# A change to a kernel

A Trainium2 kernel in raw Bass. Each change is traced through the code before it is run; then its result is given, and at the end why.

## The inputs

From the reference program:

~~~python
kernel_name = 'mk_decoder_preln_d1_seqx_r8_d85b9a'
~~~

The reference program's inputs, by name, type and shape:

~~~text
x: float32 [16, 56, 128]
ctx_1024: float32 [16, 1500, 128]
fside_BxS2_0: float32 [16, 1500]
L0_attn_qkv_w: float32 [384, 128]
L0_attn_qkv_b: float32 [384]
L0_attn_proj_w: float32 [128, 128]
L0_attn_proj_b: float32 [128]
L0_xattn_Wq: float32 [128, 128]
L0_xattn_Wk: float32 [128, 128]
L0_xattn_Wv: float32 [128, 128]
L0_xattn_Wo: float32 [128, 128]
L0_ffn_Wg: float32 [128, 32]
L0_ffn_W1: float32 [32, 128, 64]
L0_ffn_W2: float32 [32, 64, 128]
L0_ffn_W3: float32 [32, 128, 64]
L0_ffn_Ws1: float32 [128, 128]
L0_ffn_Ws2: float32 [128, 128]
L0_ffn_Ws3: float32 [128, 128]
~~~

## The kernel

This version passes the check below. Parts that the changes do not touch are left out, as marked.

~~~python
from contextlib import ExitStack
import numpy as np
import concourse.bass as bass
from concourse import mybir
from concourse.alu_op_type import AluOpType as ALU
F32 = mybir.dt.float32
F16 = mybir.dt.float16
U32 = mybir.dt.uint32
ACT = mybir.ActivationFunctionType
AX = mybir.AxisListType
B, S, D, H = 16, 56, 128, 16
HD = D // H
NKEY, KT = 1500, 12
KP = NKEY // KT
T = B * S
TT = T // 128
G = 4
HG = H // G
BIG = 32768.0
TWO_BIGS = float(np.array([BIG, BIG], np.float16).view(np.float32)[0])
SQ = float(HD) ** 0.5
SCALE = 1.0 / SQ
VW = H * (HD + 1)
NE, TOPK, HE = 32, 4, 64
CAP = 4 * T * TOPK // NE
NP = NE // 2
NW = 4
CH = NKEY // 3
ROUNDS = 6
ND = KT // 2
MAXROW = 127
HI_ROW, LO_ROW = 3, 7
# ... lines 33 to 40 stand in the diff
MISC = ["V0", "V1", "sel", "K0", "tr", "K1", "mt", "K2", "V2"]
SMALL = {2: "sel", 3: "tr", 4: "mt"}
# ... lines 43 to 51 left out
    return (prep_live if use[0] in "KV" else live)(r, c + OFFSET[use[0]]) or tail(r, c, use) is not None
# ... lines 53 to 58 left out
def misc_index(r, c, use):
    i = 3 * r + c if isinstance(r, int) else c
# ... lines 61 to 66 stand in the diff
    return (1, d + 3) if d < 3 else (2, d - 3)
def self_uses(j):
# ... lines 69 to 75 left out
def build(nc, x_d, ctx_d, bias_d, qkv_w, qkv_b, proj_w, proj_b, wq, wk, wv, wo,
          wg, w1, w2, w3, ws1, ws2, ws3, out_d):
    with ExitStack() as stack:
        sb = lambda n, s, d: stack.enter_context(nc.sbuf_tensor(n, s, d))
# ... lines 80 to 87 stand in the diff
        zero = sb("zero", [128, 1, 1], F32)
        ones_h = sb("ones_h", [128, 128], F16)
        before = sb("before", [128, 128], F16)
        pairsel = sb("pairsel", [128, NP, 2, HE], F16)
        expert_no = sb("expert_no", [128, NE], F32)
        wnat = sb("wnat", [128, 8, 128], F32)
# ... lines 94 to 103 stand in the diff
        xn = sb("xn", [128, TT, D], F32)
        stats = sb("stats", [128, TT, 6], F32)
# ... lines 106 to 108 left out
        xt1 = sb("xt1", [128, T], F16)
        xt2 = sb("xt2", [128, T], F16)
# ... lines 111 to 123 stand in the diff
        ch = sb("ch", [128, 2, KT, D], F16)
        ct = [sb(f"ct{n}", [128, 2, KT, 128], F16) for n in range(3)]
        k32 = sb("k32", [128, NKEY], F32)
        k12 = sb("k12", [128, 2, NKEY], F16)
# ... lines 128 to 142 stand in the diff
        heads = sb("heads", [S, 144], F32)
# ... lines 144 to 165 left out
        ps = stack.enter_context(nc.psum_tensor("ps", [128, 8, 512], F32))
# ... lines 167 to 169 left out
        mxb = ps[:, 2:6, :]
# ... lines 171 to 177 stand in the diff
        mask_ok = sem("mask_ok")
        w_loaded = sem("w_loaded")
        b_loaded = sem("b_loaded")
        x_loaded = sem("x_loaded")
        bias_loaded = sem("bias_loaded")
        wt_psum = sem("wt_psum")
        wt1_ok = sem("wt1_ok")
        wt2_ok = sem("wt2_ok")
# ... lines 186 to 188 left out
        xt_psum = sem("xt_psum")
# ... lines 190 to 205 stand in the diff
        mself_ok = sem("mself_ok")
        mselft_psum = sem("mselft_psum")
        mselfr_ok = sem("mselfr_ok")
        mself_row = sem("mself_row")
        st_done = sem("st_done")
# ... lines 211 to 215 left out
        misc_done = sem("misc_done")
        misc_read = sem("misc_read")
# ... lines 218 to 220 left out
        xb_ok = sem("xb_ok")
        x_ok = sem("x_ok")
        bias_step = sem("bias_step")
        brow_ok = sem("brow_ok")
        ctx_loaded = [sem(f"ctx_loaded{n}") for n in range(2)]
        ch_ok = [sem(f"ch{part}_ok") for part in (1, 2)]
# ... lines 227 to 231 left out
        mrow_in = [sem(f"mrow_in{n}") for n in range(3)]
# ... lines 233 to 261 left out
        X = ((0, 512), (512, T))
        OUT_TILES = ((0, HALF // 128), (HALF // 128, TT))
        SELF_W, CROSS_W = 0, 4
        def by_group(w):
            return w.rearrange("p (g j e) -> p g j e", g=G, j=HG)
        def by_column(w):
            return w.rearrange("p (j e g) -> p g j e", j=HG, g=G)
        def split_matmul(out, a1, a2, b1, b2):
            nc.tensor.matmul(out, a1, b1, start=True, stop=False)
            nc.tensor.matmul(out, a1, b2, start=False, stop=False)
            return nc.tensor.matmul(out, a2, b1, start=False, stop=True)
# ... lines 273 to 284 left out
        def scores_before(r, c):
            return B + 2 * KT * (3 * r + c)
# ... lines 287 to 293 stand in the diff
            sp.dma_start(xs[:], x_d.rearrange("b s d -> (b s) d").rearrange("(j p) d -> p j d", p=128)
                         ).then_inc(x_loaded, 16)
# ... lines 296 to 310 stand in the diff
                if b >= 2:
                    sp.wait_ge(ch_ok[1], b - 1)
                else:
                    sp.wait_ge(ctx_clear, 1)
                sp.dma_start(ctx[b % 2][0:KP], ctx_d[b].rearrange("(p t) d -> p t d", t=KT)
                             ).then_inc(ctx_loaded[b % 2], 16)
            def transpose_ctx(b):
                if b >= B:
                    return
                if b >= 3:
                    sp.wait_ge(*use_filled(0, b - 3, "V2"))
                for part in range(2):
                    sp.wait_ge(ch_ok[part], b + 1)
                    if part:
                        sp.wait_ge(*turned(0, 0, b))
                    elif b:
# ... lines 327 to 348 stand in the diff
                else:
                    sp.wait_ge(k_ok, 3 * b)
                for row, part in ((0, 0), (1, 1), (2, 0)):
# ... lines 352 to 359 stand in the diff
            sp.wait_ge(big_ok, 1)
# ... lines 361 to 363 left out
            transpose_ctx(1)
# ... lines 365 to 383 stand in the diff
                for k, w in enumerate((a, b_, c_)):
# ... lines 385 to 387 left out
            sp.wait_ge(st_done, scores_before(0, B - 2))
# ... lines 389 to 407 left out
            sp.wait_ge(out_ok, 32)
        @block.gpsimd
        def _(pool):
            steps = [0]
            def step(ins):
                steps[0] += 1
                ins.then_inc(const_step, 1)
                pool.wait_ge(const_step, steps[0])
# ... lines 416 to 431 stand in the diff
            pool.wait_ge(ctx_clear, 1)
# ... lines 433 to 453 left out
            def split_keys(b, j):
                if b >= B:
                    return
                cols = slice(CH * j, CH * j + CH)
# ... lines 458 to 463 left out
                pool.wait_ge(k_step, 3 * (b - 1) + j + 1)
# ... lines 465 to 504 stand in the diff
                last = select(out=pairsel[:], in_=pairsel[:], compare_op=ALU.not_equal, fill=1.0, base=-row0,
                              pattern=[[-2, NP], [-1, 2], [0, HE]], channel_multiplier=1)
# ... lines 507 to 545 left out
        def _(pe):
# ... lines 547 to 559 left out
            def project(weight, half, bank, done):
                cols = slice(HALF * half, HALF * half + HALF)
                split_matmul(ps[:, bank, 0:HALF], wt1[:, weight], wt2[:, weight],
                             xt1[:, cols], xt2[:, cols]).then_inc(done, 1)
# ... lines 564 to 596 left out
            for half in range(2):
# ... lines 598 to 643 stand in the diff
                    mm(obank[32 * quad:32 * quad + 27, 0:168], vt[0:keys, 27 * quad:27 * quad + 27],
                       pt[0:keys, 168 * quad:168 * quad + 168], start=first, stop=last_, skip_group_check=True)
                for quad in range(4):
                    done = mm(obank[32 * quad:32 * quad + 9, 168:224], vt[0:keys, 108 + 9 * quad:117 + 9 * quad],
                              pt[0:keys, 672 + S * quad:672 + S * quad + S], start=False, stop=last_,
                              skip_group_check=True)
                done.then_inc(pv_done, 1)
            def pick_heads():
# ... lines 652 to 654 left out
                last.then_inc(misc_done, 1)
            def self_step(r, c):
                j, k = 2 * r + c, c % 2
                if self_live(r, c):
                    tokens = bass.ds(S * j, S)
                    if not (isinstance(r, int) and j < 2):
# ... lines 661 to 668 stand in the diff
                        pe.wait_ge(vself_ok, j - 1)
                    mm(mbank[k][0:S, 0:D], xt1[:, tokens], wt1[:, SELF_W + 2], start=True, stop=False)
# ... lines 671 to 673 left out
                if self_live(r, c - 3):
                    pe.wait_ge(misc_read, self_index(r, c, "tr"))
                    tr(misc[:, 0:128], tok[:], ident[:]).then_inc(misc_done, 1)
# ... lines 677 to 710 left out
            def max_round(r, c, off, k):
                b, n = 3 * r + c + off, (c + off) % 3
                part, cols = k // 2, slice(CH * (k // 2), CH * (k // 2) + CH)
# ... lines 714 to 716 left out
                for j in range(HG):
                    if j % 2 == 0 and not (isinstance(r, int) and b == 0 and k == 0):
# ... lines 719 to 727 stand in the diff
            def pv_tile(r, c, t):
                pe.wait_ge(exp_done, scores_before(r, c) + 2 * t + 2)
                if t == 0:
                    pe.wait_ge(misc_read, uses_before(r, c))
                    pe.wait_ge(o_read, B + 3 * r + c)
                times_v(v[c % 3][:, t], p[t % 4], KP, t == 0, t == KT - 1)
            def scores(r, c, s, halves=(0, 1)):
                if s == 0:
                    pe.wait_ge(mrow_in[c % 3], 16 * (r + c // 3 + 1))
                for half in halves:
                    pe.wait_ge(exp_done, scores_before(r, c) + 2 * s + half - 1)
# ... lines 739 to 745 stand in the diff
                if not used(r, c, use):
# ... lines 747 to 752 left out
                pe.wait_ge(misc_read, misc_index(r, c, use))
# ... lines 754 to 759 left out
            def small_use(r, c, use):
                if not used(r, c, use):
                    return
                pe.wait_ge(misc_read, misc_index(r, c, use))
# ... lines 764 to 766 left out
                elif use == "tr":
                    pe.wait_ge(tok_ok, 3 * r + c + 1)
# ... lines 769 to 775 stand in the diff
                        small_use(r, c, SMALL[d])
# ... lines 777 to 867 left out
            for half, (a, z) in enumerate(OUT_TILES):
                pe.wait_ge(yt_ok, half + 1)
                for j in range(a, z):
                    last = tr(ps[:, half, 128 * (j - a):128 * (j - a) + 128], yt[:, 128 * j:128 * j + 128], ident[:])
                last.then_inc(yt_psum, 1)
# ... lines 873 to 890 stand in the diff
                if n == 2:
                    A(xt32[:, a:z], ps[:, bank, 0:z - a], ACT.Copy)
# ... lines 893 to 924 stand in the diff
                if early(r, c):
                    A(k12[:, 0, cols], use_bank(r, c, f"K{j}")[:, 0:CH], ACT.Copy).then_inc(k1_ok, 1)
# ... lines 927 to 929 left out
                A(k32[:, cols], misc[:, 0:CH], ACT.Copy).then_inc(misc_read, 1)
            def take_values(r, c, j):
                act.wait_ge(*use_filled(r, c, f"V{j}"))
                A(v[c % 3][0:KP, 4 * j:4 * j + 4, :].rearrange("p t (h e) -> p t h e", h=H)[:, :, :, 0:HD],
                  use_bank(r, c, f"V{j}")[0:KP, :].rearrange("p (t h e) -> p t h e", t=4, h=H), ACT.Copy
                  ).then_inc(use_read(r, c, "V0")[0], 1)
            take = {"K": take_keys, "V": take_values}
# ... lines 937 to 944 stand in the diff
                take[use[0]](0, 0, int(use[1]))
            def self_step(r, c):
                j, k = 2 * r + c, c % 2
                if self_live(r, c):
                    act.wait_ge(st_done, j + 1)
                    if not (isinstance(r, int) and j < 2):
                        act.wait_ge(pv_done, j - 1)
                    A(p[k][0:S].rearrange("p (a c) -> p a c", a=2), sbank[k][0:S, :, 0:448], ACT.Exp,
                      scale=SCALE).then_inc(exp_done, 1)
# ... lines 954 to 963 left out
                if isinstance(r, int) and j == OUT_STEP + 4:
                    act.wait_ge(q_psum, 3)
                    A(q1[:, 0:HALF], ps[:, 5, 0:HALF], ACT.Copy).then_inc(q1_ok, 1)
# ... lines 967 to 970 left out
            for c in (0, 1, 2):
                self_step(0, c)
            for j in range(3, B + 3):
                self_step(j // 2, j % 2)
            for use in ("K0", "K1", "K2"):
                take[use[0]](0, 1, int(use[1]))
            norm_out(1, 1, 1, xt_psum, 4)
            act.wait_ge(pv_done, B)
            def exponential(r, c, s, half):
                tile = B + KT * (3 * r + c) + s
                act.wait_ge(st_done, scores_before(r, c) + 2 * s + half + 1)
# ... lines 982 to 985 left out
            def iteration(r, c):
                i = 3 * r + c
                for d in range(ND):
                    use = SMALL.get(d)
                    if use and used(r, c, use):
                        act.wait_ge(misc_done, misc_index(r, c, use) + 1)
                        if use == "sel":
                            act.wait_ge(tok_ok, 3 * r + c)
                            A(heads[:], misc[0:S, 0:144], ACT.Copy).then_inc(misc_read, 1)
# ... lines 995 to 1001 stand in the diff
                    use = LARGE[d]
# ... lines 1003 to 1054 left out
        def _(dve):
# ... lines 1056 to 1068 left out
            def norm_apply(n, half):
                dve.wait_ge(rstd_ok, 2 * n + half + 1)
                for j in range(*TILES[half]):
                    V.tensor_scalar(xn[:, j], xs[:, j], mv[:, j, 0:1], rstd[:, j:j + 1],
                                    ALU.subtract, ALU.mult).then_inc(xn_ok, 1)
            def norm_out(n, half, bank, done):
                a, z = X[half]
                dve.wait_ge(xt1_ok, 2 * n + half + 1)
# ... lines 1077 to 1164 stand in the diff
                dve.wait_ge(norm_step, batches + 1)
                V.tensor_tensor(tok[0:S, 0:96].rearrange("p (a k e) -> p k a e", a=4, k=3), part[:, 0:3, :, 0:HD],
                                rec[:, 0:3, :].rearrange("p k (a o) -> p k a o", o=1).to_broadcast([S, 3, 4, HD]),
                                ALU.mult)
                V.tensor_tensor(tok[0:S, 96:128].rearrange("p (a e) -> p a e", a=4), part[:, 3, :, 0:HD],
                                rec[:, 3, :].rearrange("p (a o) -> p a o", o=1).to_broadcast([S, 4, HD]),
                                ALU.mult).then_inc(done, 1)
            def self_step(r, c):
                j, k = 2 * r + c, c % 2
                if self_live(r, c):
# ... lines 1175 to 1177 left out
                    V.tensor_tensor(v[2][0:S, k].rearrange("p (h e) -> p h e", h=H)[:, :, 0:HD],
                                    mbank[k][0:S, 0:D].rearrange("p (h e) -> p h e", h=H),
                                    bv[:].rearrange("p (h e) -> p h e", h=H), ALU.add).then_inc(vself_ok, 1)
# ... lines 1181 to 1186 stand in the diff
                    add_to_x(TILES[0], misc, misc_read)
                    dve.wait_ge(misc_read, self_index(r, c, "out") + 1)
# ... lines 1189 to 1210 left out
            def step(ins):
                steps[0] += 1
                ins.then_inc(rt_step, 1)
                dve.wait_ge(rt_step, steps[0])
# ... lines 1215 to 1351 left out
def kernel(**inputs):
# ... lines 1353 to 1358 left out
    for name in _INS:
        a = _np.ascontiguousarray(inputs[name])
        arrays[f"in_{name}"] = a
        args.append(nc.dram_tensor(f"in_{name}", a.shape, _mybir.dt.from_np(a.dtype), kind="ExternalInput").ap())
    out = nc.dram_tensor("out", (B, S, D), _mybir.dt.float32, kind="ExternalOutput").ap()
    (x, ctx, bias, qkv_w, qkv_b, proj_w, proj_b, wq, wk, wv, wo, wg, w1, w2, w3, ws1, ws2, ws3) = args
# ... lines 1365 to 1367 left out
~~~

## The check

Each version is built for the chip and then run in the instruction-level simulator with its race detector on. The run must end, and the outputs must be finite and agree with the reference within bounds. A version can fail by a data race, a semaphore race, a deadlock, NaN or inf, wrong values, a read of memory that it has not written, or a refusal by the build. The simulator fills memory that was never written with NaN and refuses most reads of bytes that still belong to an earlier tile. The race detector takes semaphore waits and drains, with what follows from them, as order. Queue order serves between TensorE's matmuls and transposes, except in the row-tile case below; on another engine it does not order a compute instruction's write after an earlier compute instruction's read, whatever the distance. It also counts as data races, when nothing orders them, two engines on one PSUM bank and 32-partition quadrant, reads included; two matmuls from different row tiles of one tiling mode into one bank and quadrant; and two Pool instructions in which different Q7 cores both read or both write the same 16 partitions, the cores being counted from each operand's start partition. A wait on an engine's compute instruction covers its earlier compute instructions. Most reads of SBUF or PSUM bytes last written under another tensor's name are refused, padding included.

## Change 1, to the kernel above

~~~diff
--- before.py
+++ after.py
@@ -33,8 +33,7 @@
 EPS = 1e-5
 HALF = T // 2
 NFIRST, NREST = 4, 4 * (G - 1)
-PARTS = [((0, 4), (4, B)), ((0, 4), (4, B // 2), (B // 2, B))]
-SELF_ROWS = 97
+PARTS = [((0, B // 2), (B // 2, B)), ((0, 4), (4, B // 2), (B // 2, B))]
 EARLY = 1
 OUT_STEP = 13
 PREP = ["K0", "K1", "K2", "V0", "V1", "V2"]
@@ -61,6 +60,8 @@
     return uses_before(r, c) + [u for u in MISC if used(0, i, u)].index(use)
 def batch_index(r, c, use):
     return misc_index(r, c - OFFSET[use[0]], use)
+def part_of(b):
+    return [a <= b < z for a, z in PARTS[1]].index(True)
 def early(r, c):
     return isinstance(r, int) and 3 * r + c < EARLY
 def round_of(d):
@@ -80,8 +81,6 @@
         sem = lambda n: stack.enter_context(nc.semaphore(n))
         ident = sb("ident", [128, 128], F32)
         identh = sb("identh", [128, 128], F16)
-        grp = sb("grp", [128, G, HG], F32)
-        headmask = sb("headmask", [128, HG], F32)
         blockmask = sb("blockmask", [128, G], F32)
         pick = sb("pick", [128, 3, 4, 9], F32)
         mhalf = sb("mhalf", [128, TT], F32)
@@ -94,10 +93,8 @@
         wt32 = sb("wt32", [128, 2, 128], F32)
         wt1 = sb("wt1", [128, 8, 128], F16)
         wt2 = sb("wt2", [128, 8, 128], F16)
-        wk3 = sb("wk3", [128, 2, G, 3, 32], F16)
         wg_sb = sb("wg_sb", [128, NE], F32)
         bq = sb("bq", [128, 2], F32)
-        bk = sb("bk", [96, G], F32)
         bv = sb("bv", [S, D], F32)
         bp = sb("bp", [128, D], F32)
         xs = sb("xs", [128, TT, D], F32)
@@ -111,13 +108,14 @@
         q1 = sb("q1", [128, T], F16)
         q2 = sb("q2", [128, T], F16)
         attn = sb("attn", [128, T], F32)
-        qs_rows = sb("qs", [128, B, H, S], F16)
-        qs = qs_rows[0:SELF_ROWS]
+        qall = sb("qall", [128, G, B, HG, S], F16)
+        qconst = sb("qconst", [32, HG * G * S], F16)
+        row_fill = sb("row_fill", [128, 2], F32)
+        row_sum = sb("row_sum", [128, 9], F32)
         late = sb("late", [128, 2, T], F32)
         qd = [late[:].rearrange("p a t -> p (a t)").bitcast(F16).rearrange("p (b h q) -> p b h q", b=B, h=HG),
               sb("qd2", [128, B, HG, S], F16)[:]]
         xt32, yt = late[:, 0], late[:, 1]
-        qsb = [sb(f"qsb{n}", [128, H, S], F16) for n in range(3)]
         ks = [sb(f"ks{n}", [128, G, NKEY], F16) for n in range(3)]
         kself = ks[2][:, :, 0:T]
         ctx = [sb(f"ctx{n}", [128, KT, D], F32) for n in range(2)]
@@ -128,15 +126,18 @@
         v = [sb(f"v{n}", [128, KT, VW], F32) for n in range(3)]
         braw = k32[0:48]
         brow = sb("brow", [48, NKEY], F16)
+        braw_rows = braw.rearrange("b (p t) -> b t p", t=KT)
+        brow_rows = brow[:].rearrange("b (t p) -> b t p", t=KT)
+        bias_lo = brow_rows[32:48]
         p = [sb(f"p{n}", [128, H * S], F32) for n in range(2)]
         p.append(wnat[:].rearrange("p n d -> p (n d)")[:, 0:H * S])
-        p.append(qs_rows[:].rearrange("p b h q -> p (b h q)").bitcast(F32)[:, 0:H * S])
+        p.append(sb("p3", [128, H * S], F32))
         mx = sb("mx", [120, 8, 3], F32)
         mcol = sb("mcol", [120, H], F32)
         fold = sb("fold", [120, S], F32)
-        mrow = sb("mrow", [H, S], F16)
-        mself = sb("mself", [112, B, 8], F32)
-        mrow_self = sb("mrow_self", [128, 112], F16)
+        mrow = sb("mrow", [G, HG * S], F16)
+        mself = sb("mself", [120, 2, B, HG], F32)
+        mrow_self = sb("mrow_self", [128, 2 * S], F16)
         osb = sb("osb", [128, 224], F32)
         rec = sb("rec", [S, 4, 4], F32)
         tok = sb("tok", [128, D], F32)
@@ -171,7 +172,11 @@
         misc = ps[:, 6, :]
         obank = ps[:, 7, :]
         ident_ok = sem("ident_ok")
-        grp_ok = sem("grp_ok")
+        row_sum_ok = sem("row_sum_ok")
+        row_fill_ok = sem("row_fill_ok")
+        qconst_ok = sem("qconst_ok")
+        kfill_ok = sem("kfill_ok")
+        qfill_ok = sem("qfill_ok")
         const_ok = sem("const_ok")
         big_ok = sem("big_ok")
         const_step = sem("const_step")
@@ -190,16 +195,15 @@
         xt1_ok = sem("xt1_ok")
         xt2_ok = sem("xt2_ok")
         q_psum = sem("q_psum")
-        bk_psum = sem("bk_psum")
         k_psum = sem("k_psum")
         q1_ok = sem("q1_ok")
         q2_ok = sem("q2_ok")
-        bk_ok = sem("bk_ok")
-        ks1_ok = sem("ks1_ok")
-        ks2_ok = sem("ks2_ok")
+        kself1_ok = sem("kself1_ok")
+        kself2_ok = sem("kself2_ok")
+        kself_in = [sem(f"kself_in{n}") for n in range(2)]
         qd_ok = [sem(f"qd_ok{n}") for n in range(3)]
         qs_ok = [sem(f"qs_ok{n}") for n in range(2)]
-        qsb_ok = [sem(f"qsb_ok{n}") for n in range(3)]
+        qx_ok = [sem(f"qx_ok{n}") for n in range(3)]
         vself_psum = sem("vself_psum")
         vself_ok = sem("vself_ok")
         mself_psum = sem("mself_psum")
@@ -287,7 +291,8 @@
         def keys_in(r, c):
             return ks_ok[c % 3], 5 * 16 * (r + c // 3 + 1)
         def queries_in(r, c):
-            return qsb_ok[c % 3], 3 * 16 * (r + c // 3 + 1)
+            k = part_of(3 * r + c)
+            return qx_ok[k], 3 * 16
         block = stack.enter_context(nc.Block())
         @block.sync
         def _(sp):
@@ -296,15 +301,18 @@
             sp.dma_start(wnat[:, 0:3, :], qkv_w.rearrange("(n p) d -> p n d", n=3)).then_inc(w_loaded, 16)
             for n, w in enumerate((proj_w, wq, wk, wv, wo)):
                 sp.dma_start(wnat[:, 3 + n, :], w).then_inc(w_loaded, 16)
-            qb = qkv_b.rearrange("(n p a) -> n p a", n=3, a=1)
+            qb = qkv_b.rearrange("(n g j e a) -> n j e g a", n=3, g=G, j=HG, a=1)
             for n in range(2):
-                sp.dma_start(bq[:, n:n + 1], qb[n]).then_inc(b_loaded, 16)
+                sp.dma_start(bq[:, n:n + 1], qb[n], allow_slow_non_contiguous=True).then_inc(b_loaded, 16)
             row = lambda a: a.rearrange("(o n) -> o n", o=1)
             sp.dma_start(bv[:], row(qkv_b[256:384]).to_broadcast([S, D])).then_inc(b_loaded, 16)
             sp.dma_start(bp[:], row(proj_b).to_broadcast([128, D])).then_inc(b_loaded, 16)
             sp.dma_start(wg_sb[:], wg).then_inc(b_loaded, 16)
             for n in range(3):
                 sp.dma_start(braw[16 * n:16 * n + 16], bias_d).then_inc(bias_loaded, 16)
+            sp.wait_ge(qconst_ok, 1)
+            sp.dma_start(qall[3::4].rearrange("p g b h q -> p (g b h q)").rearrange("p (n x) -> p n x", n=B),
+                         qconst[:].rearrange("p (n x) -> p n x", n=1).to_broadcast([32, B, H * S])).then_inc(qfill_ok, 16)
             def load_ctx(b):
                 if b >= B:
                     return
@@ -327,22 +335,25 @@
                         sp.wait_ge(*turned(1, 0, b - 1))
                     sp.dma_start_transpose(out=ct[b % 3][:, part], in_=ch[:, part].rearrange("p t d -> p (t d)")
                                            ).then_inc(ct_ok[part][b % 3], 16)
-            def query_stacks(k):
-                a, z = PARTS[0][k]
-                sp.wait_ge(qd_ok[k], 5)
-                for g in range(G):
-                    for row0, part in ((0, 0), (32, 0), (64, 1)):
-                        sp.dma_start(qs[row0:row0 + 32, a:z, HG * g:HG * g + HG, :],
-                                     qd[part][32 * g:32 * g + 32, a:z]).then_inc(qs_ok[k], 16)
+            def query_rows(n, k, done):
+                a, z = PARTS[n][k]
+                sp.wait_ge(qd_ok[k], 10 if n and k < 2 else 5)
+                for row, part in ((0, 0), (1, 0), (2, 1)):
+                    sp.dma_start(qall[row::4, :, a:z].rearrange("p g b h q -> p g (b h q)"),
+                                 qd[part][:, a:z].rearrange("p b h q -> p (b h q)")).then_inc(done, 16)
+            def self_keys(half):
+                cols = slice(HALF * half, HALF * half + HALF)
+                sp.wait_ge(kself2_ok, half + 1)
+                sp.wait_ge(kfill_ok, 1)
+                for row, part in ((0, 0), (1, 1), (2, 0)):
+                    sp.dma_start(ks[2][row::4, :, cols], k12[:, part, cols]).then_inc(kself_in[half], 16)
+            def cross_queries(k):
+                sp.wait_ge(st_done, PARTS[1][k][1])
+                query_rows(1, k, qx_ok[k])
             def bias_rows(b):
                 for row, row0 in ((HI_ROW, 0), (LO_ROW, 32)):
                     sp.dma_start(ks[b % 3][row::32], brow[row0 + b:row0 + b + 1].rearrange("o (n k) -> o n k", n=1)
                                  .to_broadcast([1, HG * G, NKEY])).then_inc(ks_ok[b % 3], 16)
-            def load_queries(b):
-                k = 0 if b < 4 else 1 if b < B // 2 else 2
-                sp.wait_ge(qd_ok[k], 10 if k < 2 else 5)
-                for row, part in ((0, 0), (1, 0), (2, 1)):
-                    sp.dma_start(qsb[b % 3][row::4], qd[part][:, b]).then_inc(qsb_ok[b % 3], 16)
             def key_stacks(b):
                 if b < EARLY:
                     sp.wait_ge(*use_read(0, b, "K2"))
@@ -352,8 +363,9 @@
                     sp.dma_start(ks[b % 3][row::4], k12[:, part]).then_inc(ks_ok[b % 3], 16)
             load_ctx(0)
             load_ctx(1)
-            query_stacks(0)
-            query_stacks(1)
+            for half in range(2):
+                query_rows(0, half, qs_ok[half])
+                self_keys(half)
             transpose_ctx(0)
             load_ctx(2)
             sp.wait_ge(brow_ok, 1)
@@ -365,19 +377,20 @@
             load_ctx(3)
             transpose_ctx(2)
             load_ctx(4)
-            load_queries(0)
+            cross_queries(0)
             key_stacks(1)
-            load_queries(1)
+            cross_queries(1)
             transpose_ctx(3)
             load_ctx(5)
             for i in range(B):
                 if i + 2 < B:
                     sp.wait_ge(st_done, scores_before(0, i))
                     key_stacks(i + 2)
-                    load_queries(i + 2)
                     bias_rows(i + 2)
+                if i == 1:
+                    cross_queries(2)
+                load_ctx(i + 6)
                 transpose_ctx(i + 4)
-                load_ctx(i + 6)
                 if i == B - 2:
                     break
             def load_experts(n, a, b_, c_):
@@ -416,16 +429,18 @@
             memset, select = nc.gpsimd.memset, nc.gpsimd.affine_select
             memset(mhalf[:], -0.5)
             memset(zero[:], 0.0)
-            memset(grp[:], 1.0)
+            memset(blockmask[:], 1.0)
+            memset(pick[:], 0.0)
             step(memset(ident[:], 0.0))
             step(select(out=ident[:], in_=ident[:], compare_op=ALU.not_equal, fill=1.0, base=0,
                         pattern=[[-1, 128]], channel_multiplier=1))
             nc.gpsimd.tensor_copy(identh[:], ident[:]).then_inc(ident_ok, 1)
-            step(select(out=grp[:], in_=grp[:], compare_op=ALU.is_ge, fill=0.0, base=0,
-                        pattern=[[-32, G], [-HD, HG]], channel_multiplier=1))
-            select(out=grp[:], in_=grp[:], compare_op=ALU.is_ge, fill=0.0, base=HD - 1,
-                   pattern=[[32, G], [HD, HG]], channel_multiplier=-1).then_inc(grp_ok, 1)
-            pool.wait_ge(grp_ok, 1)
+            step(select(out=blockmask[:], in_=blockmask[:], compare_op=ALU.is_ge, fill=0.0, base=0,
+                        pattern=[[-32, G]], channel_multiplier=1))
+            select(out=blockmask[:], in_=blockmask[:], compare_op=ALU.is_ge, fill=0.0, base=31,
+                   pattern=[[32, G]], channel_multiplier=-1).then_inc(mask_ok, 1)
+            step(select(out=pick[:], in_=pick[:], compare_op=ALU.not_equal, fill=1.0, base=0,
+                        pattern=[[-9, 3], [-32, 4], [-1, 9]], channel_multiplier=1))
             for n in range(2):
                 last = memset(ctx[n][96:128], 0.0)
             last.then_inc(ctx_clear, 1)
@@ -465,40 +480,26 @@
                 nc.gpsimd.tensor_tensor(k12[:, 1, cols], k32[:, cols], k12[:, 0, cols], ALU.subtract).then_inc(k_ok, 1)
             def send_maxima(i):
                 pool.wait_ge(misc_read, misc_index(0, i, "mt") + 1)
-                pool.dma_start(qsb[(i + 1) % 3][MAXROW:MAXROW + 1], mrow[:]).then_inc(mrow_in[(i + 1) % 3], 16)
+                pool.dma_start(qall[MAXROW:MAXROW + 1, :, i + 1].rearrange("o g h q -> o g (h q)"), mrow[:]).then_inc(mrow_in[(i + 1) % 3], 16)
             rstd_of(0, 0)
             rstd_of(0, 1)
             pool.wait_ge(rstd_ok, 2)
-            memset(ks[2][0:96, :, T:NKEY], BIG)
-            step(memset(ks[2][96:128].rearrange("p g k -> p (g k)").bitcast(F32), TWO_BIGS))
+            pool.wait_ge(kself2_ok, 2)
             split_first(0)
             split_second(0)
-            pool.wait_ge(ch_ok[1], 1)
-            for n in range(2):
-                memset(ks[n][:].rearrange("p g k -> p (g k)").bitcast(F32), TWO_BIGS)
-            for n in range(3):
-                step(memset(qsb[n][:], 0.0))
-                for row, fill in ((HI_ROW, BIG), (LO_ROW, 1.0)):
-                    last = select(out=qsb[n][:].rearrange("p (g h) q -> p g h q", g=G),
-                                  in_=qsb[n][:].rearrange("p (g h) q -> p g h q", g=G), compare_op=ALU.not_equal,
-                                  fill=fill, base=-row, pattern=[[0, G], [-32, HG], [0, S]], channel_multiplier=1)
-                    if row == HI_ROW:
-                        step(last)
-            last.then_inc(big_ok, 1)
-            pool.wait_ge(big_ok, 1)
             for n in range(3):
                 last = memset(v[n][:], 1.0)
             last.then_inc(ones_ok, 1)
+            for n in range(2):
+                memset(ks[n][:].rearrange("p g k -> p (g k)").bitcast(F32), TWO_BIGS)
+            memset(ks[2][:, :, T:NKEY], BIG).then_inc(big_ok, 1)
             split_first(1)
             split_second(1)
-            step(memset(pick[:], 0.0))
             memset(ones_h[:], 1.0)
             memset(before[:], 1.0)
-            memset(pairsel[:], 0.0)
+            step(memset(pairsel[:], 0.0))
             nc.gpsimd.iota(expert_no[:], pattern=[[1, NE]], base=0, channel_multiplier=0,
                            allow_small_or_imprecise_dtypes=True)
-            step(select(out=pick[:], in_=pick[:], compare_op=ALU.not_equal, fill=1.0, base=0,
-                        pattern=[[-9, 3], [-32, 4], [-1, 9]], channel_multiplier=1))
             select(out=before[:], in_=before[:], compare_op=ALU.is_gt, fill=0.0, base=0,
                    pattern=[[1, 128]], channel_multiplier=-1)
             for row0 in (0, 32):
@@ -598,46 +599,41 @@
                 transpose_norm(0, half, 2 + half, xt_psum)
             pe.wait_ge(wt2_ok, 2)
             pe.wait_ge(xt2_ok, 2)
+            pe.wait_ge(b_loaded, 5 * 16)
             for half in range(2):
                 project(SELF_W, half, 4 + half, q_psum)
-            pe.wait_ge(b_loaded, 5 * 16)
-            for g in range(G):
-                for k in range(3):
-                    last = mm(ps[32 * k:32 * k + 32, 0, g:g + 1], ident[:, 32 * g:32 * g + 32], bq[:, 1:2],
-                              start=True, stop=True)
-            last.then_inc(bk_psum, 1)
-            for u in range(2 * G):
-                g, cols = u // 2, slice(HALF * (u % 2), HALF * (u % 2) + HALF)
-                if u == 3:
-                    pe.wait_ge(bk_ok, 1)
-                if u >= 4:
-                    pe.wait_ge(ks2_ok, u - 3)
-                k1w, k2w = (wk3[:, n, g].rearrange("p a c -> p (a c)") for n in range(2))
-                split_matmul(ps[0:96, (1, 6, 7, 0)[u % 4], 0:HALF], k1w, k2w, xt1[:, cols], xt2[:, cols]
-                             ).then_inc(k_psum, 1)
-            def self_maxima(r):
+                project(SELF_W + 1, half, 6 + half, k_psum)
+            def self_round(m):
+                r, odd = m // 2, m % 2
+                if m > 1:
+                    pe.wait_ge(mself_ok, m - 1)
                 for k in range(4):
                     b = 4 * r + k
-                    if not (isinstance(r, int) and r == 0):
-                        pe.wait_ge(mself_ok, b - 3)
-                    for pair in range(8):
-                        last = mm(ps[0:112, k, S * pair:S * pair + S],
-                                  qs[0:96, bass.ds(b, 1), 2 * pair:2 * pair + 2, :].rearrange("p o h q -> p (o h q)"),
-                                  kself[0:96, pair // 2, bass.ds(S * b, S)], start=True, stop=True)
-                    last.then_inc(mself_psum, 1)
+                    for j in range(HG):
+                        for upper in range(2):
+                            g = odd + 2 * upper
+                            last = mm(ps[64 * upper:64 * upper + S, 4 * odd + j, S * k:S * k + S],
+                                      qall[32 * j:32 * j + 31, g, b, j], kself[32 * j:32 * j + 31, g, S * b:S * b + S],
+                                      start=True, stop=True)
+                last.then_inc(mself_psum, 1)
             pe.wait_ge(q2_ok, 2)
-            pe.wait_ge(ks2_ok, 8)
-            pe.wait_ge(qs_ok[0], 12 * 16)
-            self_maxima(0)
-            pe.wait_ge(qs_ok[1], 12 * 16)
-            for r in range(1, B // 4):
-                self_maxima(r)
-            pe.wait_ge(mself_ok, B)
-            tr(ps[:, 0, 0:112], mself[:].rearrange("p b k -> p (b k)"), ident[0:112, 0:112]).then_inc(mselft_psum, 1)
+            pe.wait_ge(kself2_ok, 2)
+            pe.wait_ge(qfill_ok, 16)
+            for half in range(2):
+                pe.wait_ge(qs_ok[half], 3 * 16)
+                pe.wait_ge(kself_in[half], 3 * 16)
+                for m in range(4 * half, 4 * half + 4):
+                    self_round(m)
+            pe.wait_ge(mself_ok, 8)
+            for upper in range(2):
+                rows = slice(64 * upper, 64 * upper + S)
+                last = mm(ps[:, 0, S * upper:S * upper + S], mself[rows].rearrange("p g b j -> p (g b j)"),
+                          ident[rows, rows], start=True, stop=True)
+            last.then_inc(mselft_psum, 1)
             for use in PREP:
                 prepare[use[0]](0, 0, int(use[1]))
             pe.wait_ge(mselfr_ok, 1)
-            pe.wait_ge(mself_row, 16)
+            pe.wait_ge(mself_row, 2 * 16)
             pe.wait_ge(prep_read["V"], 3)
             def times_v(vt, pt, keys, first, last_):
                 for quad in range(4):
@@ -661,8 +657,7 @@
                         pe.wait_ge(exp_done, j - 1)
                     for g in range(G):
                         last = mm(sbank[k][0:S, g // 2, 224 * (g % 2):224 * (g % 2) + 224],
-                                  kself[0:SELF_ROWS, g, tokens],
-                                  qs[0:SELF_ROWS, bass.ds(j, 1), HG * g:HG * g + HG, :].rearrange("p o h q -> p (o h q)"),
+                                  kself[:, g, tokens], qall[:, g, j].rearrange("p h q -> p (h q)"),
                                   start=True, stop=True)
                     last.then_inc(st_done, 1)
                     if not (isinstance(r, int) and j < 2):
@@ -719,9 +714,7 @@
                         pe.wait_ge(mx_read, 2 * (ROUNDS * b + k) - 1 + j // 2)
                     for upper in range(2):
                         g = k % 2 + 2 * upper
-                        first, width = S * (HG * g + j), S if upper else 64
-                        last = mm(mxb[64 * upper:64 * upper + width, j, 0:CH],
-                                  qsb[n][32 * j:32 * j + 31].rearrange("p h q -> p (h q)")[:, first:first + width],
+                        last = mm(mxb[64 * upper:64 * upper + S, j, 0:CH], qall[32 * j:32 * j + 31, g, b, j],
                                   ks[n][32 * j:32 * j + 31, g, cols], start=True, stop=True)
                     if j % 2:
                         last.then_inc(mx_psum, 1)
@@ -739,7 +732,7 @@
                     for g in (2 * half, 2 * half + 1):
                         last = mm(stb[half][0:KP, 224 * (g % 2):224 * (g % 2) + 224],
                                   ks[c % 3][:, g, KP * s:KP * s + KP],
-                                  qsb[c % 3][:, HG * g:HG * g + HG].rearrange("p h q -> p (h q)"),
+                                  qall[:, g, 3 * r + c].rearrange("p h q -> p (h q)"),
                                   start=True, stop=True)
                     last.then_inc(st_done, 1)
             def large_use(r, c, use, part=None):
@@ -769,7 +762,9 @@
                     tr(misc[:, 0:128], tok[:], ident[:]).then_inc(misc_done, 1)
                 elif use == "mt":
                     pe.wait_ge(mcol_ok, 3 * r + c + 2)
-                    mm(misc[0:H, 0:S], mcol[:], fold[:], start=True, stop=True).then_inc(misc_done, 1)
+                    for j in range(HG):
+                        last = mm(misc[0:G, S * j:S * j + S], mcol[:, j::HG], fold[:], start=True, stop=True)
+                    last.then_inc(misc_done, 1)
             def iteration(r, c):
                 for d in range(ND):
                     if d in SMALL:
@@ -873,18 +868,18 @@
         @block.scalar
         def _(act):
             A = nc.scalar.activation
+            act.wait_ge(ident_ok, 1)
+            act.wait_ge(row_fill_ok, 1)
+            A(qconst[:], zero[0:32].rearrange("p a b -> p (a b)").to_broadcast([32, H * S]), ACT.Identity,
+              bias=row_fill[0:32, 1:2]).then_inc(qconst_ok, 1)
+            A(kself, zero[:].to_broadcast([128, G, T]), ACT.Identity, bias=row_fill[:, 0:1]).then_inc(kfill_ok, 1)
             for half in range(2):
                 act.wait_ge(wt_psum, half + 1)
                 src = ps[:, half, :].rearrange("p (n e) -> p n e", n=4)
-                if half == 0:
-                    A(wk3[:, 0], src[:, SELF_W + 1].rearrange("p (g a c) -> p g a c", g=G, a=1).to_broadcast([128, G, 3, 32]),
-                      ACT.Copy)
+                for n in range(2):
+                    A(by_column(wt1[:, 4 * half + n]), by_group(src[:, n]), ACT.Copy)
                 A(wt32[:, half], src[:, 3], ACT.Copy)
-                plain = slice(2 * half, 4)
-                if half:
-                    for n in range(2):
-                        A(by_column(wt1[:, 4 + n]), by_group(src[:, n]), ACT.Copy)
-                A(wt1[:, 4 * half + plain.start:4 * half + 4], src[:, plain], ACT.Copy).then_inc(wt1_ok, 1)
+                A(wt1[:, 4 * half + 2], src[:, 2], ACT.Copy).then_inc(wt1_ok, 1)
             def norm_out(n, half, bank, done, count):
                 a, z = X[half]
                 act.wait_ge(done, count)
@@ -893,32 +888,28 @@
                 A(xt1[:, a:z], ps[:, bank, 0:z - a], ACT.Copy).then_inc(xt1_ok, 1)
             def second_queries(n, k):
                 a, z = PARTS[n][k]
-                act.wait_ge(q2_ok, 2 * n + (2 if n == 0 or k == 2 else 1))
+                act.wait_ge(q2_ok, (3 + k // 2) if n else k + 1)
                 if n:
                     for m in range(2):
-                        act.wait_ge(qs_ok[m], 12 * 16)
-                mask = blockmask if n else headmask
+                        act.wait_ge(qs_ok[m], 3 * 16)
                 for h in range(HG):
                     A(qd[1][:, a:z, h, :], q2[:].rearrange("p (b q) -> p b q", b=B)[:, a:z], ACT.Copy,
-                      scale=mask[:, h:h + 1]).then_inc(qd_ok[k], 1)
+                      scale=blockmask[:, h:h + 1]).then_inc(qd_ok[k], 1)
             for half in range(2):
                 norm_out(0, half, 2 + half, xt_psum, half + 1)
             act.wait_ge(b_loaded, 5 * 16)
-            for half in range(2):
+            act.wait_ge(mask_ok, 1)
+            for half in range(2):
+                cols = slice(HALF * half, HALF * half + HALF)
                 act.wait_ge(q_psum, half + 1)
-                A(q1[:, HALF * half:HALF * half + HALF], ps[:, 4 + half, 0:HALF], ACT.Identity,
-                  bias=bq[:, 0:1]).then_inc(q1_ok, 1)
-            act.wait_ge(mask_ok, 1)
-            second_queries(0, 0)
-            act.wait_ge(bk_psum, 1)
-            A(bk[:], ps[0:96, 0, 0:G], ACT.Copy).then_inc(bk_ok, 1)
-            act.wait_ge(bk_ok, 1)
-            for u in range(2 * G):
-                g, cols = u // 2, slice(HALF * (u % 2), HALF * (u % 2) + HALF)
-                act.wait_ge(k_psum, u + 1)
-                A(kself[0:96, g, cols], ps[0:96, (1, 6, 7, 0)[u % 4], 0:HALF], ACT.Identity,
-                  bias=bk[:, g:g + 1]).then_inc(ks1_ok, 1)
-            second_queries(0, 1)
+                A(q1[:, cols], ps[:, 4 + half, 0:HALF], ACT.Identity, bias=bq[:, 0:1]).then_inc(q1_ok, 1)
+                act.wait_ge(k_psum, half + 1)
+                A(k12[:, 0, cols], ps[:, 6 + half, 0:HALF], ACT.Identity, bias=bq[:, 1:2]).then_inc(kself1_ok, 1)
+                second_queries(0, half)
+            act.wait_ge(bias_loaded, 3 * 16)
+            A(braw, braw, ACT.Copy, scale=SQ).then_inc(bias_step, 1)
+            act.wait_ge(bias_step, 1)
+            A(brow_rows, braw_rows, ACT.Copy, scale=1.0 / BIG).then_inc(bias_step, 1)
             def take_keys(r, c, j):
                 act.wait_ge(*use_filled(r, c, f"K{j}"))
                 cols = slice(CH * j, CH * j + CH)
@@ -937,8 +928,10 @@
             act.wait_ge(mselft_psum, 1)
             A(mrow_self[:], ps[:, 0, 0:112], ACT.Copy, scale=1.0 / BIG).then_inc(mselfr_ok, 1)
             act.wait_ge(mselfr_ok, 1)
-            act.dma_start(qs[96:97].rearrange("o b (k h) q -> o (b k) (h q)", k=8), mrow_self[:]
-                          ).then_inc(mself_row, 16)
+            act.wait_ge(qfill_ok, 16)
+            for upper in range(2):
+                act.dma_start(qall[MAXROW:MAXROW + 1, 2 * upper:2 * upper + 2].rearrange("o g b h q -> o (g b h q)"),
+                              mrow_self[:, S * upper:S * upper + S]).then_inc(mself_row, 16)
             act.wait_ge(ones_ok, 1)
             act.wait_ge(brow_ok, 1)
             for use in PREP:
@@ -995,7 +988,7 @@
                         if use == "tr":
                             A(attn[:, bass.ds(S * (i - 1), S)], misc[:, 0:S], ACT.Copy).then_inc(misc_read, 1)
                         if use == "mt":
-                            A(mrow[:], misc[0:H, 0:S], ACT.Copy, scale=1.0 / BIG).then_inc(misc_read, 1)
+                            A(mrow[:], misc[0:G, 0:HG * S], ACT.Copy, scale=1.0 / BIG).then_inc(misc_read, 1)
                     if live(r, c):
                         exponential(r, c, 2 * d, 0)
                         exponential(r, c, 2 * d, 1)
@@ -1077,88 +1070,72 @@
                 V.tensor_tensor(xt2[:, a:z], ps[:, bank, 0:z - a], xt1[:, a:z], ALU.subtract).then_inc(done, 1)
             def first_queries(n, k):
                 a, z = PARTS[n][k]
-                dve.wait_ge(q1_ok, 2 * n + (2 if n == 0 or k == 2 else 1))
+                dve.wait_ge(q1_ok, (3 + k // 2) if n else k + 1)
                 if n:
                     for m in range(2):
-                        dve.wait_ge(qs_ok[m], 12 * 16)
+                        dve.wait_ge(qs_ok[m], 3 * 16)
                 shape = [128, z - a, HG, S]
-                mask = blockmask if n else headmask
                 V.tensor_tensor(qd[0][:, a:z],
                                 q1[:].rearrange("p (b o q) -> p b o q", b=B, o=1)[:, a:z].to_broadcast(shape),
-                                mask[:].rearrange("p (a h b) -> p a h b", a=1, b=1).to_broadcast(shape),
+                                blockmask[:].rearrange("p (a h b) -> p a h b", a=1, b=1).to_broadcast(shape),
                                 ALU.mult).then_inc(qd_ok[k], 1)
             def add_to_x(tiles, bank, done):
                 a, z = tiles
                 V.tensor_tensor(xs[:, a:z], xs[:, a:z],
                                 bank[:, 0:128 * (z - a)].rearrange("p (j d) -> p j d", d=D), ALU.add
                                 ).then_inc(done, 1)
+            V.memset(ps[32:64, 2:6, 384:512], 0.0)
+            dve.wait_ge(ident_ok, 1)
+            V.tensor_reduce(row_sum[0:32, 0:8], ident[0:32, 0:32].rearrange("p (j e) -> p e j", j=HG), axis=AX.X, op=ALU.add)
+            V.tensor_reduce(row_sum[:, 8:9], ident[:].rearrange("p (j x) -> p j x", j=HG)[:, :, HI_ROW:LO_ROW + 1:4],
+                            axis=AX.XY, op=ALU.add).then_inc(row_sum_ok, 1)
+            dve.wait_ge(row_sum_ok, 1)
+            V.scalar_tensor_tensor(row_fill[0:32, 1:2], row_sum[0:32, 0:1], BIG, row_sum[0:32, 1:2], ALU.mult, ALU.add)
+            V.tensor_scalar(row_fill[:, 0:1], row_sum[:, 8:9], -BIG, BIG, ALU.mult, ALU.add).then_inc(row_fill_ok, 1)
             dve.wait_ge(x_loaded, 16)
             for half in range(2):
                 norm_stats(0, half)
             for half in range(2):
                 norm_apply(0, half)
-            dve.wait_ge(grp_ok, 1)
-            V.tensor_reduce(blockmask[:], grp[:], axis=AX.X, op=ALU.add)
-            V.tensor_reduce(headmask[:], grp[:].rearrange("p g h -> p h g"), axis=AX.X, op=ALU.add).then_inc(mask_ok, 1)
             for half in range(2):
                 dve.wait_ge(wt1_ok, half + 1)
-                if half == 0:
-                    V.tensor_tensor(wk3[:, 1], ps[:, 0, 128:256].rearrange("p (g a c) -> p g a c", g=G, a=1)
-                                    .to_broadcast([128, G, 3, 32]), wk3[:, 0], ALU.subtract)
-                src, plain = ps[:, half, :].rearrange("p (n e) -> p n e", n=4), slice(2 * half, 4)
-                if half:
-                    for n in range(2):
-                        V.tensor_tensor(by_column(wt2[:, 4 + n]), by_group(src[:, n]), by_column(wt1[:, 4 + n]),
-                                        ALU.subtract)
-                V.tensor_tensor(wt2[:, 4 * half + plain.start:4 * half + 4], src[:, plain],
-                                wt1[:, 4 * half + plain.start:4 * half + 4], ALU.subtract).then_inc(wt2_ok, 1)
+                src = ps[:, half, :].rearrange("p (n e) -> p n e", n=4)
+                for n in range(2):
+                    V.tensor_tensor(by_column(wt2[:, 4 * half + n]), by_group(src[:, n]), by_column(wt1[:, 4 * half + n]),
+                                    ALU.subtract)
+                V.tensor_tensor(wt2[:, 4 * half + 2], src[:, 2], wt1[:, 4 * half + 2], ALU.subtract).then_inc(wt2_ok, 1)
             for half in range(2):
                 norm_out(0, half, 2 + half, xt2_ok)
-            dve.wait_ge(bias_loaded, 3 * 16)
-            V.tensor_scalar(braw, braw, SQ, None, ALU.mult).then_inc(bias_step, 1)
-            dve.wait_ge(bias_step, 1)
-            by_tile = braw.rearrange("b (p t) -> b t p", t=KT)
-            rows = brow[:].rearrange("b (t p) -> b t p", t=KT)
-            V.tensor_scalar(rows, by_tile, 1.0 / BIG, None, ALU.mult).then_inc(bias_step, 1)
-            dve.wait_ge(bias_step, 2)
-            V.scalar_tensor_tensor(rows[32:48], rows[32:48], -BIG, by_tile[32:48], ALU.mult, ALU.add).then_inc(brow_ok, 1)
             dve.wait_ge(b_loaded, 5 * 16)
+            dve.wait_ge(mask_ok, 1)
             for half in range(2):
                 cols = slice(HALF * half, HALF * half + HALF)
                 dve.wait_ge(q1_ok, half + 1)
                 V.scalar_tensor_tensor(q2[:, cols], ps[:, 4 + half, 0:HALF], bq[:, 0:1], q1[:, cols],
                                        ALU.add, ALU.subtract).then_inc(q2_ok, 1)
-            dve.wait_ge(mask_ok, 1)
-            first_queries(0, 0)
-            for u in range(2 * G):
-                g, cols = u // 2, slice(HALF * (u % 2), HALF * (u % 2) + HALF)
-                dve.wait_ge(ks1_ok, u + 1)
-                V.scalar_tensor_tensor(kself[32:64, g, cols], ps[32:64, (1, 6, 7, 0)[u % 4], 0:HALF], bk[32:64, g:g + 1],
-                                       kself[32:64, g, cols], ALU.add, ALU.subtract).then_inc(ks2_ok, 1)
-            first_queries(0, 1)
+                first_queries(0, half)
+                dve.wait_ge(kself1_ok, half + 1)
+                V.scalar_tensor_tensor(k12[:, 1, cols], ps[:, 6 + half, 0:HALF], bq[:, 1:2], k12[:, 0, cols],
+                                       ALU.add, ALU.subtract).then_inc(kself2_ok, 1)
             def take_keys(j):
                 dve.wait_ge(k1_ok, j + 1)
                 V.tensor_tensor(k12[:, 1, CH * j:CH * j + CH], use_bank(0, 0, f"K{j}")[:, 0:CH],
                                 k12[:, 0, CH * j:CH * j + CH], ALU.subtract).then_inc(prep_read["K"], 1)
-            def self_maxima(r):
-                for k in range(4):
-                    b = 4 * r + k
-                    dve.wait_ge(mself_psum, b + 1)
-                    V.tensor_reduce(mself[:, bass.ds(b, 1), :].rearrange("p o k -> p (o k)"),
-                                    ps[0:112, k, 0:8 * S].rearrange("p (k s) -> p k s", k=8),
-                                    axis=AX.X, op=ALU.max, negate=True).then_inc(mself_ok, 1)
+            def self_round(m):
+                r, odd = m // 2, m % 2
+                dve.wait_ge(mself_psum, m + 1)
+                V.tensor_reduce(mself[:, odd, 4 * r:4 * r + 4].rearrange("p b j -> p j b"),
+                                ps[0:120, 4 * odd:4 * odd + 4, 0:4 * S].rearrange("p j (b s) -> p j b s", b=4),
+                                axis=AX.X, op=ALU.max, negate=True).then_inc(mself_ok, 1)
             for n in range(2):
                 V.memset(p[n][:], 0.0)
             V.memset(mcol[:], 0.0)
             V.memset(tok[:], 0.0).then_inc(tok_ok, 1)
             V.tensor_tensor(fold[:], ident[0:120, 0:S], ident[0:120, 64:120], ALU.add).then_inc(clear_ok, 1)
-            self_maxima(0)
-            for r in range(1, B // 4):
-                self_maxima(r)
+            for m in range(8):
+                self_round(m)
             for j in range(3):
                 take_keys(j)
-            V.tensor_tensor(xs[:], xs[:], bp[:].rearrange("p (o d) -> p o d", o=1).to_broadcast([128, TT, D]),
-                            ALU.add).then_inc(xb_ok, 1)
             def normalize(batches, src, done):
                 part = src[0:S, 0:144].rearrange("p (k a e) -> p k a e", k=4, a=4)
                 V.reciprocal(rec[:], part[:, :, :, HD]).then_inc(norm_step, 1)
@@ -1181,6 +1158,12 @@
                 if self_live(r, c - 2):
                     dve.wait_ge(misc_done, self_index(r, c, "sel") + 1)
                     normalize(j - 2, misc, misc_read)
+                if j == 4:
+                    dve.wait_ge(bias_step, 2)
+                    V.scalar_tensor_tensor(bias_lo, bias_lo, -BIG, braw_rows[32:48], ALU.mult, ALU.add).then_inc(brow_ok, 1)
+                if j == 8:
+                    V.tensor_tensor(xs[:], xs[:], bp[:].rearrange("p (o d) -> p o d", o=1).to_broadcast([128, TT, D]),
+                                    ALU.add).then_inc(xb_ok, 1)
                 if isinstance(r, int) and j == OUT_STEP:
                     dve.wait_ge(xb_ok, 1)
                     dve.wait_ge(misc_done, self_index(r, c, "out") + 1)
~~~

### Trace

1. The hunks, in order.
- Constants: `PARTS[0]` becomes halves of 8 batches; `SELF_ROWS` goes; `part_of` comes.
- SBUF: `grp`, `headmask`, `wk3`, `bk`, `qs_rows`, `qsb` go; `qall`, `qconst`, `row_fill`, `row_sum`, `p3` come; `mrow` and `mself` change shape.
- Bias views: `braw_rows`, `brow_rows`, `bias_lo`.
- Semaphores: `row_sum_ok`, `row_fill_ok`, `qconst_ok`, `kfill_ok`, `qfill_ok`, `kself1_ok`, `kself2_ok`, `kself_in`, `qx_ok`.
- SP: a permuted `bq` load, the constant fill of `qall[3::4]`, `query_rows`, `self_keys`, `cross_queries`; `load_ctx(i + 6)` now precedes `transpose_ctx(i + 4)`.
- Pool: masks built directly, fills reordered, maxima sent to `qall` row 127.
- PE: k projections in banks 6 and 7, `self_round` over eight banks, new operands from `qall`, "mt" as four matmuls.
- ACT: fills of `qconst` and `kself`, q and k by halves, bias scaling moved here, two row DMAs.
- DVE: a PSUM memset, row sums, halves; the low bias part and its `brow_ok` move into `self_step` at `j == 4`; `xb_ok` moves to `j == 8`.

2. Space. `qall` is 4*16*4*56*2 = 28672 B per partition, the size of the removed `qs_rows`. Added: `qconst` 7168, `p3` 3584, about 336 for `mrow`, 44 for row sums. Removed: `qsb` 5376, `wk3` 1536, about 100 of masks. Net growth is near 4.1 KB. Declarations in left-out lines prevent a full total, so the sum does not decide anything.

3. Start-up fills. DVE reduces `ident` after `ident_ok`, waits `row_sum_ok`, and writes `row_fill`. ACT waits `row_fill_ok` and writes `qconst` and then `kself`. For row 0 of a 32-block no HI/LO entry exists, so `row_fill[:, 0]` is BIG; for partitions 3 and 7 of `ident.rearrange(... j=HG)[:, :, 3:8:4]` the sum is 1, giving 0. The bias rows of `kself` are therefore zero. Does Pool's `zero` reach ACT? `ident_ok` comes on a later Pool instruction than the memset of `zero`, and a wait covers earlier ones. The order holds.

4. `qall` writes. The constant fill goes to partitions 3, 7, ..., 127; `query_rows` goes to residues 0, 1 and 2 mod 4. These are disjoint. Row 127 is overwritten by ACT's DMAs only after `act.wait_ge(qfill_ok, 16)`. Cross queries wait for `st_done` of 8, 8 and 16 before replacing self queries of parts ending at 4, 8 and 16 (`PARTS[1][k][1]` gives 4, 8, 16), so each part has been read.

5. `self_round` in PSUM. The reduce reads partitions 0:120 while matmuls write 0:56 and 64:120. Are partitions 56:64 unwritten? Banks 0 and 1 held full 128-partition weight transposes, 2 and 3 the x transposes, and 4 to 7 the `HALF` = 448 column projections; columns 0:224 are thus written everywhere. The added memset `ps[32:64, 2:6, 384:512]` covers the columns that `CH` = 500 later reads. It precedes `xn_ok` on DVE, on which the x transposes depend. The matmul for m reuses the bank set of m-2 and waits `mself_ok` at m-1. That count matches.

6. `k12` reuse. `self_keys` DMAs read `k12`; ACT's early `take_keys` rewrites it. ACT first waits `mselft_psum`, and PE reaches that increment only after `pe.wait_ge(kself_in[half], 3 * 16)` for both halves. The reads are over by then.

7. Removed bias block. Before, DVE ran the three bias operations and incremented `brow_ok` ahead of all attention work. Now ACT does two of them (`bias_step` 1 and 2) before PREP. The third is in DVE's `self_step`:
`if j == 4: dve.wait_ge(bias_step, 2)` ... `.then_inc(brow_ok, 1)`.
Who waits on `brow_ok`? SP does, after `load_ctx(2)`; and ACT does, in unchanged lines after the row DMAs: `act.wait_ge(ones_ok, 1)`, `act.wait_ge(brow_ok, 1)`, then `for use in PREP:`. Only after that come ACT's `self_step(0, c)` calls. Can DVE reach the increment without ACT passing this wait?

8. Trace with `brow_ok` = 0. ACT's queue is strict FIFO by the Trainium skill's PSUM page, and a blocked wait stops everything behind it. ACT has issued no self exponential, so `exp_done` = 0.
- PE also takes `prepare` and then `pe.wait_ge(prep_read["V"], 3)`. Values are taken by ACT in the PREP loop, through `use_read(r, c, "V0")`. The helper body is left out, so the weight is put on the next point.
- PE `self_step` at j = 0 and 1 needs no exponential for its score bank. The scores at j = 2 stand behind `pe.wait_ge(exp_done, j - 1)`, which is `exp_done >= 1`. This never comes. PE issues no scores for batch 2, and so neither its value product nor its head selection.
- DVE at j = 2 has `dve.wait_ge(misc_done, self_index(r, c, "sel") + 1)` for batch 0, whose heads come from `p[0]`, which ACT must write. Even if that count were met, j = 4 waits for the "sel" of batch 2, and this wait stands before the `if j == 4` block in the same function.

The cycle is: ACT waits `brow_ok` from DVE; DVE waits `misc_done` from PE; PE waits `exp_done` from ACT.

9. Does another increment of `brow_ok` exist? The old one, on the `rows[32:48]` instruction, is deleted in the hunk before DVE's `self_step`. The printed new one is its replacement. An increment in left-out, unchanged lines would have made the former single-step protocol meaningless, since the wait guards the finished `brow` with value 1. Nothing printed breaks the cycle. SP stops at its own `brow_ok` wait too, which withholds later transposes but adds no release.

10. Remaining places. The "mt" matmul uses `mcol[:, j::HG]`, four columns into four partitions, matching `mrow` [G, HG*S]. `mself` rows 64:120 pair with `ident[64:120, 64:120]`, giving contraction 56. `xb_ok` at j = 8 precedes its wait at `OUT_STEP` = 13. `load_ctx(i + 6)` before `transpose_ctx(i + 4)` waits for `ch_ok[1]` of i + 5, Pool's cast of the batch loaded earlier into the other buffer; the casts that release it are left out, and step 8 stops the program sooner.

11. Weighing. The fills, the `qall` rewrites and the PSUM reads close on printed waits. The `brow_ok` cycle involves only semaphore values and occurs on every schedule, before the first softmax of self-attention. The forecast is that the run stops with ACT, DVE, PE and SP waiting on one another; a build refusal over space is the lesser alternative.

Verdict before the run: it deadlocks (chance of passing: 4 in 100).

### Result

The version failed with a data race.

~~~text
PsumBankConflict: PSUM bank conflict (core 0): PE WRITE(ps) and the earlier PE WRITE(ps) both use PSUM bank 0, partitions 0-31, and nothing orders them: the earlier instruction is PE instruction #284 and engine PE is only synchronized with PE instructions through #283. PSUM collision: two Tensor Engine matmuls from different row tiles (stationary operands at SBUF partitions 0 and 64, tiling mode 64x128) write the same PSUM bank quadrant (partitions 0-127 and 0-127) without ordering. The PE array runs different row tiles of one tiling mode concurrently; on trn2 this is NRT error 1004 (PSUM_COLLISION) at 4 or more fp32 columns per matmul and silently wrong sums at 1-2 columns.
Prior Instruction I-1212 :  PE Matmult wait:S[mself_ok]>=8 out=[dt.float32@ps_set:[[4096, 128], [1, 56]]] in=[dt.float32@ident_set:[[128, 56], [1, 56]], dt.float32@mself_set:[[128, 56], [1, 128]]] start_tensor_calc=True stop_tensor_calc=True tile_size=(64, 128) tile_position=(0, 0) 
Current Instruction I-1213 :  PE Matmult out=[dt.float32@ps_set+56:[[4096, 128], [1, 56]]] in=[dt.float32@ident_set+8256:[[128, 56], [1, 56]], dt.float32@mself_set+8192:[[128, 56], [1, 128]]] start_tensor_calc=True stop_tensor_calc=True tile_size=(64, 128) tile_position=(64, 0)  update:S[mselft_psum]++1
~~~

## Trying a fix

The message names PE #284 (I-1212), stationary `mself` rows 0:56, tile position (0, 0), and I-1213, rows 64:120, tile position (64, 0). Both are the `upper` matmuls over `mself[rows]`, written in change 1, and both write all 128 partitions of bank 0; only queue order lies between them, which does not serve across row tiles. A repair can use one row tile. Contracting all 120 rows does, with `ident` columns 0:56 and 64:120 selecting; rows 56:64 hold finite reductions and meet zeros. A second bank could meet left-out `prepare` lines. Within `self_round` and within `max_round`, each row tile keeps to its own banks. Behind this stands the cycle of steps 7 and 8, set off by moving `brow_ok` to `j == 4`: the low part must precede DVE's `take_keys`.

~~~diff
--- before.py
+++ after.py
@@ -627,7 +627,6 @@
             pe.wait_ge(mself_ok, 8)
             for upper in range(2):
-                rows = slice(64 * upper, 64 * upper + S)
-                last = mm(ps[:, 0, S * upper:S * upper + S], mself[rows].rearrange("p g b j -> p (g b j)"),
-                          ident[rows, rows], start=True, stop=True)
+                last = mm(ps[:, 0, S * upper:S * upper + S], mself[:].rearrange("p g b j -> p (g b j)"),
+                          ident[0:120, 64 * upper:64 * upper + S], start=True, stop=True)
             last.then_inc(mselft_psum, 1)
             for use in PREP:
@@ -1135,4 +1134,6 @@
             for m in range(8):
                 self_round(m)
+            dve.wait_ge(bias_step, 2)
+            V.scalar_tensor_tensor(bias_lo, bias_lo, -BIG, braw_rows[32:48], ALU.mult, ALU.add).then_inc(brow_ok, 1)
             for j in range(3):
                 take_keys(j)
@@ -1159,7 +1160,4 @@
                     dve.wait_ge(misc_done, self_index(r, c, "sel") + 1)
                     normalize(j - 2, misc, misc_read)
-                if j == 4:
-                    dve.wait_ge(bias_step, 2)
-                    V.scalar_tensor_tensor(bias_lo, bias_lo, -BIG, braw_rows[32:48], ALU.mult, ALU.add).then_inc(brow_ok, 1)
                 if j == 8:
                     V.tensor_tensor(xs[:], xs[:], bp[:].rearrange("p (o d) -> p o d", o=1).to_broadcast([128, TT, D]),
~~~

Both matmuls now start at stationary partition 0 with 120 rows, so no second row tile exists, and the sums gain only zeros. `bias_step` reaches 2 before ACT waits for `mselft_psum`, so DVE can raise `brow_ok` after its eight rounds and before it needs ACT's prepared keys. No count or space total changes. The risk is a later race among the reordered fills or query loads, which the early stop could have hidden. Chance of passing: 73 in 100.

The patched version gave wrong values.

~~~text
output 0 (16, 56, 128): relative error 3.713e-01 (under 2e-2 is asked for); farthest at (15, 50, 78): 3.3295860290527344 for 0.2884884476661682
~~~

### A second try, on top of the first

The first fault is gone and the run now ends; another fault that it hid shows, in the values. Change 1 fills `qconst` with one bias per partition, `row_fill[0:32, 1:2]`, so rows 3 and 7 of every 32-row block of `qall` hold BIG and 1 for all four heads of a group. The deleted `select` on `qsb`, pattern `[-32, HG]`, filled block j for head j alone. `bias_rows` puts the bias into every `row::32` of `ks`. `max_round` contracts one block and counts it once; `scores` contracts all 128 rows and adds four times the bias. Self-attention escapes, since `kself` has zeros there. The repair must mask by head: partition n of `qconst` takes BIG where n is 8h and 1 where n is 8h + 1, read straight from `ident`. Scaling by a quarter would spoil the maxima.

~~~diff
--- before.py
+++ after.py
@@ -111,5 +111,5 @@
         qall = sb("qall", [128, G, B, HG, S], F16)
         qconst = sb("qconst", [32, HG * G * S], F16)
-        row_fill = sb("row_fill", [128, 2], F32)
+        row_fill = sb("row_fill", [128, 1 + HG], F32)
         row_sum = sb("row_sum", [128, 9], F32)
         late = sb("late", [128, 2, T], F32)
@@ -870,6 +870,8 @@
             act.wait_ge(ident_ok, 1)
             act.wait_ge(row_fill_ok, 1)
-            A(qconst[:], zero[0:32].rearrange("p a b -> p (a b)").to_broadcast([32, H * S]), ACT.Identity,
-              bias=row_fill[0:32, 1:2]).then_inc(qconst_ok, 1)
+            for h in range(HG):
+                last = A(qconst[:].rearrange("p (m h q) -> p m h q", m=G, h=HG)[:, :, h],
+                         zero[0:32].to_broadcast([32, G, S]), ACT.Identity, bias=row_fill[0:32, 1 + h:2 + h])
+            last.then_inc(qconst_ok, 1)
             A(kself, zero[:].to_broadcast([128, G, T]), ACT.Identity, bias=row_fill[:, 0:1]).then_inc(kfill_ok, 1)
             for half in range(2):
@@ -1086,9 +1088,9 @@
             V.memset(ps[32:64, 2:6, 384:512], 0.0)
             dve.wait_ge(ident_ok, 1)
-            V.tensor_reduce(row_sum[0:32, 0:8], ident[0:32, 0:32].rearrange("p (j e) -> p e j", j=HG), axis=AX.X, op=ALU.add)
             V.tensor_reduce(row_sum[:, 8:9], ident[:].rearrange("p (j x) -> p j x", j=HG)[:, :, HI_ROW:LO_ROW + 1:4],
                             axis=AX.XY, op=ALU.add).then_inc(row_sum_ok, 1)
             dve.wait_ge(row_sum_ok, 1)
-            V.scalar_tensor_tensor(row_fill[0:32, 1:2], row_sum[0:32, 0:1], BIG, row_sum[0:32, 1:2], ALU.mult, ALU.add)
+            V.scalar_tensor_tensor(row_fill[0:32, 1:1 + HG], ident[0:32, 0:32:8], BIG, ident[0:32, 1:32:8],
+                                   ALU.mult, ALU.add)
             V.tensor_scalar(row_fill[:, 0:1], row_sum[:, 8:9], -BIG, BIG, ALU.mult, ALU.add).then_inc(row_fill_ok, 1)
             dve.wait_ge(x_loaded, 16)
~~~

Each chunk of 896 columns is four repeats of (h, q), and the period of `qall` past its batch index is also 224, so the masked fill lands on the right heads. Block j then carries the bias once for head j, in maxima and scores alike. `qconst_ok` still rises once, on the last of four ACT instructions; `row_fill` grows by 12 bytes. A further wrong value elsewhere in the change is the main risk. Chance of passing: 88 in 100.

The patched version passed the check.

The runs confirm that the three mends together pass; none ran alone, so the `brow_ok` cycle stays untested, nor did a chip run the patched version. The patch cures the faults and gives up only the low part's place at `j == 4`. "the low part must precede DVE's `take_keys`" holds only while ACT waits for `brow_ok` before PREP. The objection to "A second bank" was a guess at left-out lines.

## Why change 1 failed

Two rules decide the case. By the Trainium skill's PSUM page, different row tiles may not access one PSUM bank at the same time, and software must order them; disjoint columns do not help. The kernel before the change made this transpose in one instruction over 112 partitions, so no second row tile wrote the bank there. A chip would be harmed too: the page reports error 1004 measured at four or more fp32 columns, and here there are 56.

The second rule is arithmetic. Where a bias row is repeated in every 32-row block and serves both a 32-row contraction and a 128-row one, its product must be zero in the blocks of the other heads, by a zero in either operand, or the full sum counts it once per block. The `[-32, HG]` pattern of the old `select` kept that.

The trace in hindsight. Step 10 missed the reported race. It said `mself` rows 64:120 "pair with `ident[64:120, 64:120]`, giving contraction 56" and stopped at shapes. It neither derived the row tiles from starts 0 and 64 nor noted the shared bank 0.

Step 11 then ranked the `brow_ok` cycle first, although ACT meets `act.wait_ge(mselft_psum, 1)` before it, so the conflict comes earlier. No run tested that cycle alone. It follows from printed waits; the patched version lacks it, since DVE now raises `brow_ok` before `take_keys`. Step 8 put DVE's stop too late: DVE would already stop in `take_keys(0)` at `dve.wait_ge(k1_ok, j + 1)`, which ACT's PREP loop must release, before any `self_step`. The cycle therefore needs only ACT and DVE, and not the PE link on `exp_done` that step 8 put into it.

Step 3 computed `row_fill[:, 0]` but left `row_fill[:, 1]` out, and step 4 checked only that the writes to `qall` were disjoint and ordered, not what they held. The wrong values of the first try's run came from there.

Three smaller slips did not decide the outcome. Step 2 gave `qconst` 7168 B, but `HG * G * S` is 896 fp16 elements, or 1792 B, so the listed sizes shrink by about 1.2 KB instead of growing by 4.1 KB, and they give no ground for the space refusal that step 11 kept as an alternative. Step 4 first named the `st_done` waits as 8, 8 and 16; the code waits for 4, 8 and 16. Step 10 said that `load_ctx(i + 6)` waits on a batch in the other buffer; `ch_ok[1] >= i + 5` covers batch i + 4, which used the same buffer.

To carry over. When one matmul or transpose is split into several with contraction of at most 64, derive each row tile from the stationary operand's start partition, and check that different row tiles of one tiling mode do not write one bank and quadrant without a wait or an explicit drain between them. When a masked fill is replaced, compute the new one for every head and block, and follow it through each contraction that reads it.
